# A change to a kernel

A Trainium2 kernel in raw Bass. Each change is traced through the code before it is run; then its result is given, and at the end why.

## The inputs

From the reference program:

~~~python
kernel_name = 'mk_conv_preact_d4_conv_nchw64_r2_ce2bee'
~~~

The reference program's inputs, by name, type and shape:

~~~text
x: float32 [4, 32, 96, 96]
L0_conv_w_qkv: float32 [96, 32]
L0_conv_rel_h: float32 [1, 14, 1, 4]
L0_conv_rel_w: float32 [1, 1, 14, 4]
L1_conv_offset_w: float32 [18, 32, 3, 3]
L1_conv_offset_b: float32 [18]
L1_conv_mask_w: float32 [9, 32, 3, 3]
L1_conv_mask_b: float32 [9]
L1_conv_dcn_w: float32 [32, 32, 3, 3]
L2_conv_w1: float32 [32, 32, 16, 16, 2]
L2_conv_w2: float32 [32, 32, 16, 16, 2]
L2_conv_lin1_w: float32 [1024, 128]
L2_conv_lin1_b: float32 [128]
L2_conv_lin2_w: float32 [128, 32]
L2_conv_lin2_b: float32 [32]
L3_conv_w_hidden: float32 [192, 32, 1, 1]
L3_conv_b_hidden: float32 [192]
L3_conv_w_dw: float32 [192, 1, 3, 3]
L3_conv_b_dw: float32 [192]
L3_conv_w_out: float32 [32, 64, 1, 1]
L3_conv_b_out: float32 [32]
~~~

## The kernel

This version passes the check below. Parts that the changes do not touch are left out, as marked.

~~~python
from contextlib import ExitStack, contextmanager
import numpy as np
import concourse.bass as bass
from concourse import mybir
F=mybir.dt.float32; ALU=mybir.AluOpType; ACT=mybir.ActivationFunctionType; AX=mybir.AxisListType
B, C, H, W = 4, 32, 96, 96
P = B * C
NPIX = H * W
ds = bass.ds
XPARTS = 6
@contextmanager
def when(eng, flag):
# ... lines 13 to 15 left out
        with eng.If(eng.value_load(flag, min_val=0, max_val=1) > 0):
            yield
def stage_norm(nc, name, x_sb, xpad, pad, far=None, x_dram=None, loads=(), zeroed=None, blocks=()):
# ... lines 19 to 21 left out
        agg = ctx.enter_context(nc.sbuf_tensor(name + "_agg", [P, 8], F))
# ... lines 23 to 30 left out
        block = ctx.enter_context(nc.Block())
        mean, var, std, rstd, t = (agg[:, k:k + 1] for k in range(5))
        @block.gpsimd
        def _(pool):
            with when(pool, far):
                if zeroed is not None:
                    nc.gpsimd.memset(zeroed, 0.0).then_inc(zeros_done, 1)
                nc.gpsimd.memset(xpad[:, 0:pad, :], 0.0)
                nc.gpsimd.memset(xpad[:, H + pad:, :], 0.0)
                nc.gpsimd.memset(xpad[:, pad:H + pad, 0:pad], 0.0)
                nc.gpsimd.memset(xpad[:, pad:H + pad, W + pad:wide], 0.0)
# ... lines 42 to 82 left out
        def _(act):
            with when(act, far):
                act.wait_ge(var_ready, 1)
                nc.scalar.activation(std, var, ACT.Sqrt).then_inc(root_ready, 1)
# ... lines 87 to 110 left out
        sb = lambda n, s, dt=F: outer.enter_context(nc.sbuf_tensor("at_" + n, s, dt))
# ... lines 112 to 118 left out
        ident = sb("ident", [P, P])
# ... lines 120 to 134 left out
            def _(sp):
                with sp.Fori(0, NROW // 2) as i:
                    for s in range(2):
                        sp.wait_ge(queries_out, i * 4 + (2 * s + 2))
                        sp.dma_start(q_dram[:, ds(i * 2 + s, 1), :, :].rearrange("p y x q -> p (y x) q"), qrow[s][:, :, :]).then_inc(stored[s], 16)
                for g in range(NVG):
                    sp.wait_ge(values_out, g + 1)
                    sp.dma_start(v_dram[g * VGROUP:(g + 1) * VGROUP, :].rearrange("(a p) c -> p a c", a=4), vrow[g % 2][:, :, :]).then_inc(stored[g % 2], 16)
                for s in range(2):
                    sp.wait_ge(stored[s], 16 * (NROW // 2 + (NVG + 1 - s) // 2))
            @block.vector
            def _(dve):
                nc.vector.tensor_scalar(relhw[:, :, :], relc[:, :].unsqueeze(2).broadcast_to([P, WIN, WIN]),
                                        half[:, 0:1], None, ALU.mult).then_inc(keys_out, 1)
                dve.wait_ge(keys_out, 1)
                nc.vector.scalar_tensor_tensor(relhw[:, :, :], relc[:, :].unsqueeze(1).broadcast_to([P, WIN, WIN]),
                                               half[:, 1:2], relhw[:, :, :], ALU.mult, ALU.add)
                with dve.Fori(0, KROWS // 2) as i:
                    for s in range(2):
                        dve.wait_ge(keys_done, i * 2 + s + 1)
                        nc.vector.tensor_copy(kp[:, ds(i * 6 + 3 * s, 3), :],
                                              ps[s][:, 0:3 * PADDED].rearrange("p (r c) -> p r c", r=3)).then_inc(keys_out, 1)
# ... lines 157 to 416 left out
        ident=np.eye(P, dtype=np.float32))
I32 = mybir.dt.int32
U32 = mybir.dt.uint32
TAPS = 9
# ... lines 421 to 423 left out
EDGE = 2
# ... lines 425 to 429 left out
def stage_deform_far(nc, x_sb, convw, biasr, coord, base_ix, dcn, ident_d, xn_d, table, x_save, far):
    with ExitStack() as ctx:
        restored = ctx.enter_context(nc.semaphore("df_restored"))
        block = ctx.enter_context(nc.Block())
        @block.sync
        def _(sp):
            with when(sp, far):
                sp.dma_start(x_sb[:, :], x_save).then_inc(restored, 16)
                sp.wait_ge(restored, 16)
    LOADS = 16 * 3 * B
    with ExitStack() as outer:
        sb = lambda n, s, dt=F: outer.enter_context(nc.sbuf_tensor("df_" + n, s, dt))
        ident = sb("ident", [P, P])
        wc = sb("wc", [3 * C, 3, 27])
        wd = sb("wd", [P, TAPS, C])
        base = sb("base", [P, UNITS, 2, TAPS])
        bias = sb("bias", [P, 27])
# ... lines 447 to 487 left out
            def _(pool):
                with when(pool, far):
                    nc.gpsimd.memset(zeros[:, :], 0.0).then_inc(zeros_ready, 1)
                    pool.wait_ge(loaded, 16 * 6)
                    nc.gpsimd.tensor_tensor(base[:, :, :, :].rearrange("p u a k -> p u (a k)"), base[:, :, :, :].rearrange("p u a k -> p u (a k)"),
                                            bias[:, 0:18].unsqueeze(1).broadcast_to([P, UNITS, 18]), ALU.add)
# ... lines 494 to 535 left out
                    def turn(g, s):
                        wait(pe, rows_ready, g, 1, 1)
                        wait(pe, staged, g, 1, -1)
                        for y in range(GROWS + 1):
                            o = y * P
                            mm = nc.tensor.transpose(ps[s][0:TX, o // 512, o % 512:o % 512 + P], rows[s][:, y, :], ident[:, :])
                        mm.then_inc(turned, 1)
# ... lines 543 to 548 left out
        with ExitStack() as ctx:
            sem = lambda n: ctx.enter_context(nc.semaphore("df_" + n))
            sbc = lambda n, s, dt=F: ctx.enter_context(nc.sbuf_tensor("df_" + n, s, dt))
            psum = lambda n, s: ctx.enter_context(nc.psum_tensor("df_" + n, s, F))
# ... lines 553 to 569 left out
            conv_done, conv_read, logit_ready, mask_ready, chain = sem("conv_done"), sem("conv_read"), sem("logit_ready"), sem("mask_ready"), sem("chain")
# ... lines 571 to 598 left out
            def _(pe):
                with when(pe, far):
# ... lines 601 to 611 left out
                    def turn(s, u):
                        wait(pe, weighted, s, UNITS, u + 1)
                        wait(pe, turned_sb, s, UNITS, u)
                        for k in range(TAPS):
                            mm = nc.tensor.transpose(tps[:, k // 4, P * (k % 4):P * (k % 4) + P], gat[u % RING][:, k, :, :], ident[:, :])
                        mm.then_inc(turned, 1)
# ... lines 618 to 668 left out
            def _(dve):
                with when(dve, far):
                    STEPS = 13
                    def coords(s, i):
# ... lines 673 to 679 left out
                        for h in range(2):
                            u0 = 12 * h
                            conv = cps[h][:, 0:324].rearrange("p (u o) -> p u o", u=12)
# ... lines 683 to 721 left out
def host_l1(ow, ob, mw, mb, dw):
    wk = np.concatenate([ow[0::2], ow[1::2], mw], 0)
    convw = np.ascontiguousarray(wk.transpose(3, 1, 2, 0).reshape(3 * C, 3, 27))
    bias = np.tile(np.concatenate([ob[0::2], ob[1::2], mb]), (P, 1))
    dcn = np.tile(dw.reshape(C, C, 9).transpose(1, 2, 0), (4, 1, 1))
# ... lines 727 to 736 left out
    return dict(convw=convw, bias=np.ascontiguousarray(bias), coord=coord, ixb=ixb, dcn=np.ascontiguousarray(dcn))
F16 = mybir.dt.float16
DR = 4
DPX = DR * W
DTILES = H // DR
HBW = 4
DBW = 2 * HBW
NBLK = W // DBW
PER = 3
DSTEPS = NBLK // PER
PX = DR * HBW
# ... lines 748 to 768 stand in the diff
        root_ready = ctx.enter_context(nc.semaphore(name + "_root_ready"))
        step_done = ctx.enter_context(nc.semaphore(name + "_step_done"))
        const_in = ctx.enter_context(nc.semaphore(name + "_const_in"))
        block = ctx.enter_context(nc.Block())
        mean, var, std, rstd, t = (agg[:, k:k + 1] for k in range(5))
        @block.sync
        def _(sp):
# ... lines 776 to 781 stand in the diff
                nc.vector.bn_stats(stats[:, k, :], x_sb[:, k * 512:(k + 1) * 512]).then_inc(step_done, 1)
            dve.wait_ge(step_done, 18)
            nc.vector.bn_aggr(agg[:, 0:2], stats[:, :, :]).then_inc(step_done, 1)
# ... lines 785 to 787 left out
            nc.vector.reciprocal(rstd, std).then_inc(step_done, 1)
            dve.wait_ge(step_done, 20)
            nc.vector.tensor_tensor(t, rstd, rstd, ALU.mult).then_inc(step_done, 1)
            dve.wait_ge(step_done, 21)
            nc.vector.tensor_tensor(t, t, var, ALU.mult).then_inc(step_done, 1)
            dve.wait_ge(step_done, 22)
            nc.vector.tensor_scalar(t, t, -0.5, 1.5, ALU.mult, ALU.add).then_inc(step_done, 1)
            dve.wait_ge(step_done, 23)
            nc.vector.tensor_tensor(rstd, rstd, t, ALU.mult).then_inc(step_done, 1)
        @block.scalar
# ... lines 798 to 830 stand in the diff
        split = sb("split", [NROWS, 2, 3, DPX], F16)
        mix = [[sb(f"mix{i}_{b}", [PATCH, COLS]) for b in range(B)] for i in range(2)]
        sampled = [sb(f"sampled{i}", [P, TAPS, 2, NBLK * PX]) for i in range(2)]
        least = sb("least", [P, DTILES])
        lowest = sb("lowest", [P, 2])
        bottom = sb("bottom", [1, 1])
        mps = [psum(f"mps{b}", [P, 512]) for b in range(B)]
# ... lines 838 to 845 stand in the diff
        corners_out, stack_in = sem("corners_out"), sem("stack_in")
# ... lines 847 to 885 stand in the diff
                side = (DR + 4) * REACH
                sp.dma_start(patch[j % 2][0:side, :, :].rearrange("p k n -> p (k n)"),
                             rows[:, :, 0:NBLK, :].rearrange("r q k n -> (r q) (k n)")).then_inc(patch_in[j % 2], 16)
                for i in range(2):
                    sp.dma_start(patch[j % 2][side + i * side // 2:side + (i + 1) * side // 2, :, :].rearrange("p k n -> p (k n)"),
# ... lines 891 to 904 stand in the diff
                    sp.wait_ge(stack_in, 32 * (j - 1))
                sp.dma_start(corner_d[j % 2, :, :], split[:, :, :, :].rearrange("p h s n -> p (h s n)")).then_inc(corners_out, 16)
            def load_stack(j):
# ... lines 908 to 912 left out
                for h in range(2):
                    sp.dma_start(stack[j % 2][DATA // 2 * h:DATA // 2 * (h + 1), :, :, :, :].rearrange("p b t k n -> p (b t) (k n)"),
                                 corner_d[j % 2, :, :].rearrange("(g r) (e n) -> (r e) g n", r=3, n=DPX)[:, :, DPX // 2 * h:DPX // 2 * (h + 1)]).then_inc(stack_in, 16)
            def save(t):
# ... lines 917 to 980 stand in the diff
                if g >= 1:
                    pe.wait_ge(pixrow_ready, g)
# ... lines 983 to 989 stand in the diff
                if k == 0:
                    pe.wait_ge(stack_in, 32 * (t + 1))
                for b in range(B):
# ... lines 993 to 997 left out
                    nc.tensor.matmul(mps[b][:, 0:COLS], selw[:, :], stack[t % 2][:, b, :, PER * k:PER * k + PER, :].rearrange("p t k n -> p k t n"), start=True, stop=True).then_inc(mix_done, 1)
            def sample(s):
# ... lines 1000 to 1006 left out
                side, n = PATCH // 2, TAPS * PX
# ... lines 1008 to 1050 stand in the diff
        def _(act):
            def bias_maps(j):
                act.wait_ge(conv_done, j + 1)
                if j >= 2:
                    act.wait_ge(map_out, 16 * B * (j - 1))
# ... lines 1056 to 1082 stand in the diff
                if j >= 1:
                    act.wait_ge(corners_out, 16 * j)
                nc.scalar.copy(split[:, 0, :, :], corner[:, :, :]).then_inc(high_ready, 1)
# ... lines 1086 to 1090 left out
            def prepare(j, part):
# ... lines 1092 to 1097 left out
                if part == 2:
                    distance_x(j, 1)
                    distance_x(j, 2)
                if part == 3:
                    hats_x(j)
            bias_maps(0)
            prepare(0, 0)
# ... lines 1105 to 1148 stand in the diff
                rest(j)
# ... lines 1150 to 1167 stand in the diff
            def relu(s, b):
                dve.wait_ge(mix_done, B * s + b + 1)
# ... lines 1170 to 1172 left out
            def keep(s, h):
                t, k = divmod(s, DSTEPS)
# ... lines 1175 to 1177 left out
                nc.vector.tensor_copy(sampled[t % 2][:, :, h, PER * PX * k:PER * PX * (k + 1)].rearrange("p t (k n) -> p t k n", k=PER),
                                      sps[h][:, 0:COLS].rearrange("p (k t n) -> p t k n", k=PER, t=TAPS)).then_inc(mix_dve, 1)
            def residual(t):
                dve.wait_ge(contracted, t + 1)
                dve.wait_ge(saved, 16 * (t + 1))
                for h in range(2):
                    xv = x_sb[:, t * DPX:t * DPX + DPX].rearrange("p (r k h c) -> p h k r c", r=DR, k=NBLK, h=2)[:, h, :, :, :]
                    half = ops[:, DPX // 2 * h:DPX // 2 * (h + 1)].rearrange("p (k r c) -> p k r c", k=NBLK, r=DR)
                    nc.vector.tensor_tensor(xv, xv, half, ALU.add).then_inc(added, 1)
            for g in range(3):
# ... lines 1188 to 1201 stand in the diff
                for k in range(DSTEPS):
                    s = DSTEPS * t + k
# ... lines 1204 to 1217 stand in the diff
            dve.wait_ge(least_ready, DTILES)
            nc.vector.tensor_reduce(lowest[:, 0:1], least[:, :], AX.X, ALU.max).then_inc(least_ready, 1)
            dve.wait_ge(least_ready, DTILES + 1)
            nc.vector.tensor_scalar(lowest[:, 1:2], lowest[:, 0:1], cap[:, 0:1], None, ALU.min).then_inc(least_ready, 1)
            dve.wait_ge(conv_done, DTILES + 1)
            nc.vector.tensor_reduce(bottom[:, :], cps[0:1, 0:P], AX.X, ALU.max).then_inc(least_ready, 1)
            dve.wait_ge(least_ready, DTILES + 3)
# ... lines 1225 to 1241 stand in the diff
    r = np.where(p < side, p // REACH, u // HBW)
    q = np.where(p < side, p % REACH, HBW * ((p - side) // (side // 2)) + u % HBW)
    sel = np.zeros((STACK, PATCH), np.float16)
# ... lines 1245 to 1252 left out
    bars = np.zeros((STACK - DATA, B, TAPS, NBLK, DR, HBW), np.float16)
    at = np.arange(HBW)
    for e in range(DR + 4):
        off = e - at[None, :] - ty[:, None]
        bars[e] = np.where((off < 0) | (off > 2), -BARRIER, 0)[None, :, None, :, None]
    for e in range(REACH):
        off = e - at[None, :] - tx[:, None]
        bars[DR + 4 + e] = np.where((off < 0) | (off > 2), -BARRIER, 0)[None, :, None, None, :]
    shifts = np.zeros((B, TAPS, 3, 7), np.float32)
    for rho in range(3):
        for c in range(3):
# ... lines 1264 to 1271 stand in the diff
FW = 2 * KY + 2 * M2
NG = 4
# ... lines 1274 to 1277 left out
def stage_fourier(nc, x_sb, fw_d, fh_d, ch_d, ih_d, iw_d, w1, w2, lin1, b1, lin2, b2, ident_d):
    with ExitStack() as outer:
        sb = lambda n, s, dt=F: outer.enter_context(nc.sbuf_tensor("fo_" + n, s, dt))
        ident = sb("ident", [P, P])
# ... lines 1282 to 1298 left out
        with ExitStack() as ctx:
            sem = lambda n: ctx.enter_context(nc.semaphore("ff_" + n))
            sbc = lambda n, s, dt=F: ctx.enter_context(nc.sbuf_tensor("ff_" + n, s, dt))
            psum = lambda n, s: ctx.enter_context(nc.psum_tensor("ff_" + n, s, F))
            stats = sbc("stats", [P, 18, 6])
            agg = sbc("agg", [P, 8])
            rows = [sbc(f"rows{i}", [P, LRows, W]) for i in range(2)]
# ... lines 1306 to 1310 left out
            rows_ready, turned, xt_ready, y_done, y_sb = sem("rows_ready"), sem("turned"), sem("xt_ready"), sem("y_done"), sem("y_sb")
            yturned, yt_sb, z_done, z_sb = sem("yturned"), sem("yt_sb"), sem("z_done"), sem("z_sb")
            block = ctx.enter_context(nc.Block())
            mean, var, std, rstd, t = (agg[:, k:k + 1] for k in range(5))
            G8 = H // LRows
            @block.sync
            def _(sp):
                loads = [(ident[:, :], ident_d), (fw[:, :], fw_d), (fh[:, :, :], fh_d), (ch[:, :, :], ch_d), (ih[:, :], ih_d),
# ... lines 1319 to 1335 left out
            def _(dve):
# ... lines 1337 to 1353 left out
                def normalise(g, s):
                    wait(dve, turned, g, 1, -1)
                    nc.vector.tensor_scalar(rows[s][:, :, :].rearrange("p r c -> p (r c)"), x_sb[:, ds(g * (LRows * W), LRows * W)],
                                            mean, rstd, ALU.subtract, ALU.mult).then_inc(rows_ready, 1)
# ... lines 1358 to 1393 left out
            def _(pe):
                pe.wait_ge(loaded_first, 64)
                def turn(g, s):
                    wait(pe, rows_ready, g, 1, 1)
                    wait(pe, xt_ready, g, 1, -1)
                    for r in range(LRows):
                        mm = nc.tensor.transpose(tps[s][0:W, r // 4, P * (r % 4):P * (r % 4) + P], rows[s][:, r, :], ident[:, :])
                    mm.then_inc(turned, 1)
# ... lines 1402 to 1442 left out
        with ExitStack() as ctx:
            sem = lambda n: ctx.enter_context(nc.semaphore("fb_" + n))
            sbc = lambda n, s, dt=F: ctx.enter_context(nc.sbuf_tensor("fb_" + n, s, dt))
            psum = lambda n, s: ctx.enter_context(nc.psum_tensor("fb_" + n, s, F))
# ... lines 1447 to 1463 left out
            zeroed, zstaged, mix_begun = sem("zeroed"), sem("zstaged"), sem("mix_begun")
            block = ctx.enter_context(nc.Block())
            @block.sync
            def _(sp):
                sp.wait_ge(o_sb, NG * GX)
                for b in range(B):
                    sp.dma_start(z[C * b:C * b + C, :, :, :].rearrange("i k y r -> i (k y r)"),
                                 o[:, b, :, :, :].rearrange("i q k y -> i (q k y)")).then_inc(moved, 16)
                sp.wait_ge(moved, 16 * B)
            @block.gpsimd
            def _(pool):
                for i in range(2):
                    nc.gpsimd.memset(zst[i][:, :, :, :, :, :], 0.0).then_inc(zeroed, 1)
# ... lines 1477 to 1575 left out
                def turn(q):
                    if q >= 2:
                        pe.wait_ge(gt_sb, q - 1)
                    nc.tensor.transpose(tps[q % 2][:, 0:P], g[:, 4 * q:4 * q + 4, :, :].rearrange("p h y r -> p (h y r)"), ident[:, :]).then_inc(gturned, 1)
# ... lines 1580 to 1614 left out
    ky = np.arange(KY)
# ... lines 1616 to 1620 left out
    kx = np.concatenate([np.arange(16), np.arange(H - 16, H)])
# ... lines 1622 to 1648 left out
def stage_fftconv(nc, x_sb, whid, wdw, bdw, wout, bout, ones_d, dft_d, out):
    with ExitStack() as outer:
        sb = lambda n, s, dt=F: outer.enter_context(nc.sbuf_tensor("fc_" + n, s, dt))
# ... lines 1652 to 1661 left out
        with ExitStack() as ctx:
            sem = lambda n: ctx.enter_context(nc.semaphore("fc_" + n))
            sbc = lambda n, s, dt=F: ctx.enter_context(nc.sbuf_tensor("fc_" + n, s, dt))
            psum = lambda n, s: ctx.enter_context(nc.psum_tensor("fc_" + n, s, F))
# ... lines 1666 to 1714 left out
            def _(pool):
                def combine(s, j):
                    m = j % 2
                    wait(pool, mul_done, s, NPP, j + 1)
                    wait(pool, back_done, s, NPP, j - 1)
                    nc.gpsimd.tensor_tensor(spo[m][:, :, :], prod[m][:, 0, :, :], prod[m][:, 1, :, :], ALU.add).then_inc(comb_done, 1)
                def body(s, i, n, first, last):
                    for j in range(NPP):
                        combine(s, j)
                strips(pool, body)
# ... lines 1725 to 1795 left out
            def _(pe):
                def rows(i, b, at, n):
# ... lines 1798 to 1864 left out
def host_l3(wh, bh, wd, bdw, wo, bo):
    wh, wd = wh.reshape(192, C), wd.reshape(192, 3, 3)
# ... lines 1867 to 1886 left out
    return dict(whid=whid, wdw=wdw, bdw=bd, wout=wout, bout=np.tile(bo, 4)[:, None], ones=ones.reshape(3, B, -1),
                dft=np.ascontiguousarray(z.transpose(1, 0, 2)).astype(np.float32))
def program(nc, a, out):
    dram = lambda n, s, dt=F: nc.dram_tensor(n, s, dt, kind="Internal").ap()
    with ExitStack() as ctx:
        x_sb = ctx.enter_context(nc.sbuf_tensor("x_sb", [P, NPIX], F))
        stage_attention(nc, a["x"], x_sb, a["wqkvT"], a["rel"], a["halves"], a["headmask"], a["ident"],
                        dram("attention_queries", [P, NROW, NROW, Q64]), dram("attention_values", [VROWS, P]))
# ... lines 1895 to 1902 stand in the diff
        stage_fourier(nc, x_sb, a["fw"], a["fh"], a["ch"], a["ih"], a["iw"], a["w1"], a["w2"],
                      a["lin1"], a["b1"], a["lin2"], a["b2"], a["ident"])
        stage_fftconv(nc, x_sb, a["whid"], a["wdw"], a["bdw"], a["wout"], a["bout"], a["ones"], a["dft"], out)
# ... lines 1906 to 1926 left out
~~~

## The check

Each version is built for the chip and then run in the instruction-level simulator with its race detector on. The run must end, and the outputs must be finite and agree with the reference within bounds. A version can fail by a data race, a semaphore race, a deadlock, NaN or inf, wrong values, a read of memory that it has not written, or a refusal by the build. The simulator fills memory that was never written with NaN and refuses most reads of bytes that still belong to an earlier tile.

## Change 1, to the kernel above

~~~diff
--- before.py
+++ after.py
@@ -748,21 +748,24 @@
 COLS = PER * TAPS * PX
 REACH = HBW + 4
 PATCH = 2 * (DR + 4) * REACH
-IROWS, ICOLS = H + 2 * EDGE + 1, W + 2 * EDGE
 PROWS, PBLK = H + 2 * EDGE, NBLK + 1
+RCOLS = REACH * PBLK
+XCOLS = W + 2 * EDGE
+RGROUPS = 6
+RROWS = RGROUPS * DR
 NROWS = TAPS * B * 3
 DATA = 36
 STACK = DATA + DR + 4 + REACH
 UNIT = 32.0
 BARRIER = 4.0
-CRING = 3
-HATS = 15
+HATS = 16
 NSTEP = DTILES * DSTEPS
+TAP_ORDER = (3, 4, 0, 1, 2, 6, 7, 8, 5)
 def relu_count(s, b):
     return b + 1 if s == 0 else 4 * s - 1 + b
 def kept_count(s, h):
     return 4 * s + 5 + h if s + 1 < NSTEP else 4 * s + 3 + h
-def stage_stats(nc, name, x_sb, agg, loads):
+def stage_stats(nc, name, x_sb, agg, loads, zeros):
     with ExitStack() as ctx:
         stats = ctx.enter_context(nc.sbuf_tensor(name + "_stats", [P, 18, 6], F))
         var_ready = ctx.enter_context(nc.semaphore(name + "_var_ready"))
@@ -776,6 +779,10 @@
             for to, source in loads:
                 sp.dma_start(to, source).then_inc(const_in, 16)
             sp.wait_ge(const_in, 16 * len(loads))
+        @block.gpsimd
+        def _(pool):
+            for tile in zeros:
+                nc.gpsimd.memset(tile, 0.0)
         @block.vector
         def _(dve):
             for k in range(18):
@@ -798,33 +805,32 @@
         def _(act):
             act.wait_ge(var_ready, 1)
             nc.scalar.activation(std, var, ACT.Sqrt).then_inc(root_ready, 1)
-def stage_deform_near(nc, x_sb, convw, convb, sel, bars, dcn, shifts, caps, ident_d, image, pixels, map_d, corner_d, x_save, far):
+def stage_deform_near(nc, x_sb, convw, convb, sel, bars, dcn, shifts, caps, ident_d, pixels, map_d, corner_d, x_save, far):
     with ExitStack() as ctx:
         sb = lambda n, s, dt=F: ctx.enter_context(nc.sbuf_tensor("dn_" + n, s, dt))
         sem = lambda n: ctx.enter_context(nc.semaphore("dn_" + n))
         psum = lambda n, s: ctx.enter_context(nc.psum_tensor("dn_" + n, s, F))
         agg = sb("agg", [P, 8])
-        wconv = sb("wconv", [3 * C, 3, C])
+        wconv = sb("wconv", [P, TAPS, C])
         bconv = sb("bconv", [P, 1])
         selw = sb("selw", [STACK, PATCH], F16)
-        wd = sb("wd", [P, TAPS, P])
+        wd = sb("wd", [P, TAPS, C])
         shift = sb("shift", [NROWS, 7])
         cap = sb("cap", [P, 1])
         ident = sb("ident", [P, P])
         stack = [sb(f"stack{i}", [STACK, B, TAPS, NBLK, PX], F16) for i in range(2)]
-        stage_stats(nc, "gn1", x_sb, agg,
+        ring = sb("ring", [P, RROWS, RCOLS])
+        border = sb("border", [P, EDGE * REACH * PBLK])
+        stage_stats(nc, "gn1", x_sb, agg, zeros=(ring[:, :, :], border[:, :]),
                     loads=((wconv[:, :, :], convw), (bconv[:, :], convb), (selw[:, :], sel), (shift[:, :], shifts), (cap[:, :], caps),
                            (wd[:, :, :], dcn), (ident[:, :], ident_d),
                            *((stack[i][DATA:STACK, :, :, :, :].rearrange("p b t k n -> p (b t k n)"), bars) for i in range(2))))
         mean, rstd = agg[:, 0:1], agg[:, 3:4]
-        chunk = [sb(f"chunk{i}", [P, DR, ICOLS]) for i in range(CRING)]
-        border = sb("border", [P, 3, ICOLS])
-        slab = [sb(f"slab{i}", [3 * C, B, DR, ICOLS]) for i in range(2)]
         maps = [sb(f"maps{i}", [P, 2, NBLK * PX]) for i in range(2)]
-        pixrow = [sb(f"pixrow{i}", [ICOLS, DR, P]) for i in range(2)]
+        pixrow = [sb(f"pixrow{i}", [XCOLS, DR, P]) for i in range(2)]
         patch = [sb(f"patch{i}", [PATCH, NBLK, P]) for i in range(2)]
-        offs = sb("offs", [NROWS, 3, DPX])
-        hat_y, off_x, mask = (offs[:, a, :] for a in range(3))
+        offs = sb("offs", [NROWS, 2, 3, DPX // 2])
+        hat_y, off_x, mask = (offs[:, :, a, :] for a in range(3))
         hat_x = sb("hat_x", [NROWS, 3, DPX])
         scaled = sb("scaled", [NROWS, DPX])
         corner = sb("corner", [NROWS, 3, DPX])
@@ -838,8 +844,7 @@
         sps = [psum(f"sps{h}", [P, 512]) for h in range(2)]
         ops = psum("ops", [P, 512])
         cps = psum("cps", [P, 512])
-        zeroed, chunk_ready, saved = sem("zeroed"), sem("chunk_ready"), sem("saved")
-        image_out, slab_in = [sem(f"image_out{i}") for i in range(2)], [sem(f"slab_in{i}") for i in range(2)]
+        chunk_ready, saved = sem("chunk_ready"), sem("saved")
         pixels_out, patch_in = [sem(f"pixels_out{i}") for i in range(2)], [sem(f"patch_in{i}") for i in range(2)]
         conv_done, maps_ready, map_out, rep_in = sem("conv_done"), sem("maps_ready"), sem("map_out"), sem("rep_in")
         hats_ready, corner_ready, high_ready, least_ready = sem("hats_ready"), sem("corner_ready"), sem("high_ready"), sem("least_ready")
@@ -847,39 +852,23 @@
         turned, pixrow_ready = sem("turned"), sem("pixrow_ready")
         mix_done, mix_dve, mix_act = sem("mix_done"), sem("mix_dve"), sem("mix_act")
         sample_done, contracted, added = sem("sample_done"), sem("contracted"), sem("added")
+        conv_half, contract_half = sem("conv_half"), sem("contract_half")
         block = ctx.enter_context(nc.Block())
-        def stored(eng, sems, each, g):
-            eng.wait_ge(sems[g % 2], each * (g // 2 + 1) + (32 if g % 2 == 0 else 0))
+        def stored(eng, g):
+            eng.wait_ge(pixels_out[g % 2], 16 * (DR + 1) * (g // 2 + 1) + (32 if g % 2 == 0 else 0))
         @block.sync
         def _(sp):
-            def store_image(g):
-                sp.wait_ge(chunk_ready, g + 1)
-                if g >= 2:
-                    stored(sp, image_out, 16, g - 2)
-                o = (EDGE + DR * g) * ICOLS
-                sp.dma_start(image[:, o:o + DR * ICOLS], chunk[g % CRING][:, :, :].rearrange("p r c -> p (r c)")).then_inc(image_out[g % 2], 16)
-            def load_slab(j):
-                for g in range(j, min(j + 2, DTILES)):
-                    stored(sp, image_out, 16, g)
-                if j >= 2:
-                    sp.wait_ge(conv_done, j - 1)
-                for ky in range(3):
-                    o = (DR * j + ky + EDGE - 1) * ICOLS
-                    sp.dma_start(slab[j % 2][C * ky:C * ky + C, :, :, :].rearrange("p b r c -> p b (r c)"),
-                                 image.rearrange("(b c) n -> c b n", b=B)[:, :, o:o + DR * ICOLS]).then_inc(slab_in[j % 2], 16)
             def store_pixels(g):
                 sp.wait_ge(pixrow_ready, g + 1)
                 if g >= 2:
-                    stored(sp, pixels_out, 80, g - 2)
-                for r in range(DR):
-                    sp.dma_start(pixels[DR * g + EDGE + r, :, 0:NBLK, :].rearrange("q k n -> k q n"),
-                                 pixrow[g % 2][0:W, r, :]).then_inc(pixels_out[g % 2], 16)
+                    stored(sp, g - 2)
                 o = DR * g + EDGE
-                sp.dma_start(pixels[o:o + DR, 0:2 * EDGE, NBLK, :].rearrange("r q n -> q r n"),
-                             pixrow[g % 2][W:ICOLS, :, :]).then_inc(pixels_out[g % 2], 16)
+                for i in range(DR):
+                    sp.dma_start(pixels[o + i, :, 0:NBLK, :].rearrange("q k n -> k q n"), pixrow[g % 2][0:W, i, :]).then_inc(pixels_out[g % 2], 16)
+                sp.dma_start(pixels[o:o + DR, 0:2 * EDGE, NBLK, :].rearrange("r q n -> q r n"), pixrow[g % 2][W:XCOLS, :, :]).then_inc(pixels_out[g % 2], 16)
             def load_patch(j):
                 for g in range(j, min(j + 2, DTILES)):
-                    stored(sp, pixels_out, 80, g)
+                    stored(sp, g)
                 if j >= 2:
                     sp.wait_ge(sample_done, DSTEPS * (j - 1))
                 rows = pixels[DR * j:DR * j + DR + 4, :, :, :]
@@ -891,14 +880,17 @@
                                  rows[:, HBW * (1 - i):HBW * (2 - i), i:NBLK + i, :].rearrange("r q k n -> r q (k n)")).then_inc(patch_in[j % 2], 16)
             def store_maps(j):
                 sp.wait_ge(maps_ready, 2 * j + 2)
-                for b in range(B):
-                    sp.dma_start(map_d[j % 2, b, :, :], maps[j % 2][C * b:C * b + 27, :, :].rearrange("p h n -> p (h n)")).then_inc(map_out, 16)
+                for c in range(B):
+                    sp.dma_start(map_d[j % 2, :, c, :, :].rearrange("h m n -> m h n"), maps[j % 2][C * c:C * c + 27, :, :]).then_inc(map_out, 16)
             def load_maps(j):
                 sp.wait_ge(map_out, 16 * B * (j + 1))
                 if j >= 1:
-                    sp.wait_ge(corner_ready, 3 * j - 1)
-                sp.dma_start(offs[:, :, :].rearrange("p a n -> p (a n)"),
-                             map_d[j % 2, :, :, :].rearrange("b (k a) n -> (b k) (a n)", a=3).unsqueeze(1).broadcast_to([B * TAPS, 3, 3 * DPX])).then_inc(rep_in, 16)
+                    sp.wait_ge(hats_ready, HATS * j - 1)
+                    sp.wait_ge(corner_ready, 3 * j - 2)
+                for h, c, b, n in ((0, 0, 0, B), (1, 1, 0, B - 1), (1, 0, B - 1, 1)):
+                    sp.dma_start(offs[3 * TAPS * b:3 * TAPS * (b + n), h, :, :].rearrange("p a n -> p (a n)"),
+                                 map_d[j % 2, h, c:c + n, :, :].rearrange("b (k a) n -> (b k) (a n)", a=3).unsqueeze(1).broadcast_to([n * TAPS, 3, 3 * DPX // 2])
+                                 ).then_inc(rep_in, 16)
             def store_corners(j):
                 sp.wait_ge(corner_ready, 3 * j + 3)
                 if j >= 2:
@@ -917,64 +909,62 @@
                 if t >= 1:
                     sp.wait_ge(saved, 16 * t)
                 sp.dma_start(x_save[:, t * DPX:(t + 1) * DPX], x_sb[:, t * DPX:(t + 1) * DPX]).then_inc(saved, 16)
-            sp.wait_ge(zeroed, 1 + 2 * CRING)
-            store_image(0)
-            store_image(1)
-            sp.dma_start(image[:, 0:EDGE * ICOLS], border[:, 0:EDGE, :].rearrange("p r c -> p (r c)")).then_inc(image_out[0], 16)
-            sp.dma_start(image[:, (H + EDGE) * ICOLS:IROWS * ICOLS], border[:, :, :].rearrange("p r c -> p (r c)")).then_inc(image_out[0], 16)
-            load_slab(0)
-            store_image(2)
-            load_slab(1)
             for y in (0, H + EDGE):
-                sp.dma_start(pixels[y:y + EDGE, :, :, :].rearrange("r q k n -> (r q k n)").rearrange("(p n) -> p n", p=P),
-                             border[:, :, :].rearrange("p r c -> p (r c)")[:, 0:EDGE * REACH * PBLK]).then_inc(pixels_out[0], 16)
+                sp.dma_start(pixels[y:y + EDGE, :, :, :].rearrange("r q k n -> (r q k n)").rearrange("(p n) -> p n", p=P), border[:, :]).then_inc(pixels_out[0], 16)
+            store_pixels(0)
             store_maps(0)
             load_maps(0)
-            store_pixels(0)
             store_pixels(1)
-            store_image(3)
+            load_patch(0)
             store_maps(1)
-            load_patch(0)
-            load_slab(2)
             load_maps(1)
             store_corners(0)
             load_stack(0)
             store_pixels(2)
-            store_image(4)
+            store_maps(2)
+            load_maps(2)
+            store_corners(1)
+            store_maps(3)
             store_pixels(3)
-            store_maps(2)
-            load_slab(3)
-            load_maps(2)
-            store_image(5)
             for t in range(DTILES):
                 if t + 1 < DTILES:
-                    store_corners(t + 1)
-                    load_patch(t + 1)
-                if t + 1 < DTILES:
                     load_stack(t + 1)
-                if t + 4 < DTILES:
-                    load_slab(t + 4)
-                save(t)
-                if t + 3 < DTILES:
-                    store_maps(t + 3)
-                if t + 6 < DTILES:
-                    store_image(t + 6)
                 if t + 3 < DTILES:
                     load_maps(t + 3)
+                if t + 1 < DTILES:
+                    load_patch(t + 1)
                 if t + 4 < DTILES:
                     store_pixels(t + 4)
+                save(t)
+                if t + 4 < DTILES:
+                    store_maps(t + 4)
+                if t + 2 < DTILES:
+                    store_corners(t + 2)
         @block.tensor
         def _(pe):
-            def conv(j, kx):
-                if kx == 0:
-                    pe.wait_ge(slab_in[j % 2], 48 * (j // 2 + 1))
+            def conv(j, u):
+                h, i = divmod(u, TAPS)
+                tap = TAP_ORDER[i]
+                ky, kx = divmod(tap, 3)
+                if u == 0:
+                    pe.wait_ge(chunk_ready, j + 2)
                     if j >= 1:
                         pe.wait_ge(maps_ready, 2 * j)
-                    pe.wait_ge(pixrow_ready, j + 2 if j < 3 else min(j + 1, DTILES))
-                for b in range(B):
-                    mm = nc.tensor.matmul(cps[C * b:C * b + C, 0:DPX], wconv[:, kx, :], slab[j % 2][:, b, :, kx + 1:kx + 1 + W],
-                                          start=(kx == 0), stop=(kx == 2))
-                if kx == 2:
+                    pe.wait_ge(pixrow_ready, min(j + 2, 4) if j < 4 else j + 1)
+                if u == TAPS:
+                    pe.wait_ge(conv_half, j + 1)
+                first = (DR * j + ky - 1) % RROWS
+                n = min(DR, RROWS - first)
+                for at, row, rows in ((0, first, n), (n, 0, DR - n)):
+                    if rows > 0:
+                        for b in range(B):
+                            c, o = (b + h) % B, EDGE - 1 + kx + HBW * h
+                            out = cps[C * c:C * c + C, DPX // 2 * h + W // 2 * at:DPX // 2 * h + W // 2 * (at + rows)]
+                            part = ring[C * b:C * b + C, row:row + rows, o:o + W].rearrange("p r (k q) -> p r k q", q=DBW)[:, :, :, 0:HBW]
+                            mm = nc.tensor.matmul(out, wconv[C * b:C * b + C, tap, :], part, start=(i == 0), stop=(i == TAPS - 1))
+                if u == TAPS - 1:
+                    mm.then_inc(conv_half, 1)
+                if u == 2 * TAPS - 1:
                     mm.then_inc(conv_done, 1)
             def turn(g):
                 pe.wait_ge(chunk_ready, g + 1)
@@ -983,7 +973,7 @@
                 if g >= 2:
                     pe.wait_ge(maps_ready, 2 * g if g >= 4 else 2 * g - 2)
                 for r in range(DR):
-                    mm = nc.tensor.transpose(cps[0:ICOLS, P * r:P * r + P], chunk[g % CRING][:, r, :], ident[:, :])
+                    mm = nc.tensor.transpose(cps[0:XCOLS, P * r:P * r + P], ring[:, DR * (g % RGROUPS) + r, 0:XCOLS], ident[:, :])
                 mm.then_inc(turned, 1)
             def spread(s):
                 t, k = divmod(s, DSTEPS)
@@ -1008,43 +998,56 @@
                 for i in range(PER):
                     for b in range(B):
                         for h in range(2):
-                            mm = nc.tensor.matmul(sps[h][C * b:C * b + C, n * i:n * i + n], patch[t % 2][side * h:side * h + side, PER * k + i, C * b:C * b + C],
+                            c = (b + h) % B
+                            mm = nc.tensor.matmul(sps[h][C * c:C * c + C, n * i:n * i + n], patch[t % 2][side * h:side * h + side, PER * k + i, C * b:C * b + C],
                                                   mix[s % 2][b][side * h:side * h + side, n * i:n * i + n], start=True, stop=True)
                 mm.then_inc(sample_done, 1)
-            def contract(t, k):
-                if k == 0:
+            def contract(t, u):
+                h, tap = 1 - u // TAPS, u % TAPS
+                if u == 0:
                     pe.wait_ge(mix_dve, kept_count(DSTEPS * t + DSTEPS - 1, 1))
                     if t >= 1:
                         pe.wait_ge(added, 2 * t)
-                mm = nc.tensor.matmul(ops[:, 0:DPX], wd[:, k, :], sampled[t % 2][:, k, :, :].rearrange("p h n -> p (h n)"), start=(k == 0), stop=(k == TAPS - 1))
-                if k == TAPS - 1:
+                if u == TAPS:
+                    pe.wait_ge(contract_half, t + 1)
+                for b in range(B):
+                    c = (b + h) % B
+                    mm = nc.tensor.matmul(ops[C * b:C * b + C, DPX // 2 * h:DPX // 2 * (h + 1)], wd[C * c:C * c + C, tap, :], sampled[t % 2][C * c:C * c + C, tap, h, :],
+                                          start=(tap == 0), stop=(tap == TAPS - 1))
+                if u == TAPS - 1:
+                    mm.then_inc(contract_half, 1)
+                if u == 2 * TAPS - 1:
                     mm.then_inc(contracted, 1)
             turn(0)
             turn(1)
-            for kx in range(3):
-                conv(0, kx)
+            for u in range(2 * TAPS):
+                conv(0, u)
             turn(2)
-            for kx in range(3):
-                conv(1, kx)
+            for u in range(2 * TAPS):
+                conv(1, u)
             turn(3)
-            for kx in range(3):
-                conv(2, kx)
+            for j in (2, 3):
+                for u in range(2 * TAPS):
+                    conv(j, u)
+            turn(4)
+            for u in range(2 * TAPS):
+                conv(4, u)
             spread(0)
             for t in range(DTILES + 1):
                 for k in range(DSTEPS):
                     s = DSTEPS * t + k
                     if s + 1 < NSTEP:
                         spread(s + 1)
-                    if t + 3 < DTILES:
-                        for kx in ((0, 1), (2,), (), ())[k]:
-                            conv(t + 3, kx)
-                    if k == 2 and t + 4 < DTILES:
-                        turn(t + 4)
-                    if t >= 1:
-                        for tap in ((), (0, 1), (2, 3, 4), (5, 6, 7, 8))[k]:
-                            contract(t - 1, tap)
+                    if k >= 1:
+                        for u in range(6 * k - 6, 6 * k):
+                            if t + 5 < DTILES:
+                                conv(t + 5, u)
+                            if t >= 1:
+                                contract(t - 1, u)
                     if t < DTILES:
                         sample(s)
+                    if k == 0 and t + 5 < DTILES:
+                        turn(t + 5)
             pe.wait_ge(least_ready, DTILES + 2)
             nc.tensor.transpose(cps[0:1, 0:P], lowest[:, 1:2], ident[:, :]).then_inc(conv_done, 1)
         @block.scalar
@@ -1056,27 +1059,32 @@
                     act.wait_ge(least_ready, j - 1)
                 for h in range(2):
                     nc.scalar.activation(maps[j % 2][:, h, :].rearrange("p (k r c) -> p k r c", k=NBLK, r=DR),
-                                         cps[:, 0:DPX].rearrange("p (r k h c) -> p h k r c", r=DR, k=NBLK, h=2)[:, h, :, :, :],
+                                         cps[:, 0:DPX].rearrange("p (h r k c) -> p h k r c", r=DR, k=NBLK, h=2)[:, h, :, :, :],
                                          ACT.Identity, bias=bconv[:, 0:1]).then_inc(maps_ready, 1)
             def distance_y(j):
-                act.wait_ge(rep_in, 16 * (j + 1))
-                rows = hat_y.rearrange("p (m r c) -> p m r c", r=DR, c=HBW)
-                for c in range(3):
-                    part = rows[:, :, c:DR:3, :]
+                act.wait_ge(rep_in, 48 * (j + 1))
+                rows = hat_y.rearrange("p h (k r c) -> p h k r c", r=DR, c=HBW)
+                for h in range(2):
+                    part = rows[:, h, :, 0:DR:3, :]
+                    nc.scalar.activation(part, part, ACT.Abs, bias=shift[:, 0:1], scale=UNIT).then_inc(hats_ready, 1)
+                for c in (1, 2):
+                    part = rows[:, :, :, c, :]
                     nc.scalar.activation(part, part, ACT.Abs, bias=shift[:, c:c + 1], scale=UNIT).then_inc(hats_ready, 1)
             def masks(j):
                 nc.scalar.activation(mask, mask, ACT.Sigmoid).then_inc(hats_ready, 1)
             def hats_y(j):
-                act.wait_ge(hats_ready, HATS * j + 3)
+                act.wait_ge(hats_ready, HATS * j + 4)
                 nc.scalar.activation(hat_y, hat_y, ACT.Relu, bias=shift[:, 6:7], scale=-1.0).then_inc(hats_ready, 1)
             def distance_x(j, q):
-                source = off_x.rearrange("p (m c) -> p m c", c=HBW)[:, :, q:HBW:3]
+                if q == 0 and j >= 1:
+                    act.wait_ge(corner_ready, 3 * j - 1)
+                source = off_x.rearrange("p h (m c) -> p h m c", c=HBW)[:, :, :, q:HBW:3]
                 for e in range(3):
                     c = 3 + (e - q) % 3
-                    nc.scalar.activation(hat_x[:, e, :].rearrange("p (m c) -> p m c", c=HBW)[:, :, q:HBW:3], source,
+                    nc.scalar.activation(hat_x[:, e, :].rearrange("p (h m c) -> p h m c", h=2, c=HBW)[:, :, :, q:HBW:3], source,
                                          ACT.Abs, bias=shift[:, c:c + 1], scale=UNIT).then_inc(hats_ready, 1)
             def hats_x(j):
-                act.wait_ge(hats_ready, HATS * j + 14)
+                act.wait_ge(hats_ready, HATS * j + 15)
                 nc.scalar.activation(hat_x[:, :, :], hat_x[:, :, :], ACT.Relu, bias=shift[:, 6:7], scale=-1.0).then_inc(hats_ready, 1)
             def high(j):
                 act.wait_ge(corner_ready, 3 * j + 2)
@@ -1105,44 +1113,46 @@
             bias_maps(1)
             for part in range(1, 4):
                 prepare(0, part)
+            bias_maps(2)
+            prepare(1, 0)
             high(0)
-            bias_maps(2)
-            for part in range(4):
+            for part in range(1, 4):
                 prepare(1, part)
+            bias_maps(3)
+            prepare(2, 0)
             high(1)
+            prepare(2, 1)
+            prepare(2, 2)
             for b in (2, 3):
                 relu(0, b)
             for t in range(DTILES):
                 for k in range(DSTEPS):
                     s = DSTEPS * t + k
+                    if k == 0 and t + 4 < DTILES:
+                        bias_maps(t + 4)
                     if s + 1 < NSTEP:
                         for b in (2, 3):
                             relu(s + 1, b)
-                    if k == 1 and t + 3 < DTILES:
-                        bias_maps(t + 3)
-                    if t + 2 < DTILES:
-                        for part in ((0, 1), (2,), (3,), ())[k]:
-                            prepare(t + 2, part)
-                        if k == 3:
-                            high(t + 2)
+                    if k == 0 and t + 2 < DTILES:
+                        prepare(t + 2, 3)
+                    if k >= 1 and t + 3 < DTILES:
+                        prepare(t + 3, k - 1)
+                    if k == 2 and t + 2 < DTILES:
+                        high(t + 2)
         @block.gpsimd
         def _(pool):
             def scale(j):
-                pool.wait_ge(hats_ready, HATS * j + 5)
+                pool.wait_ge(hats_ready, HATS * j + 6)
                 if j >= 1:
                     pool.wait_ge(corner_ready, 3 * j - 1)
-                nc.gpsimd.tensor_tensor(scaled[:, :], hat_y, mask, ALU.mult).then_inc(corner_ready, 1)
+                nc.gpsimd.tensor_tensor(scaled[:, :].rearrange("p (h n) -> p h n", h=2), hat_y, mask, ALU.mult).then_inc(corner_ready, 1)
             def corners(j):
-                pool.wait_ge(hats_ready, HATS * j + 15)
+                pool.wait_ge(hats_ready, HATS * j + 16)
                 pool.wait_ge(corner_ready, 3 * j + 1)
                 nc.gpsimd.tensor_tensor(corner[:, :, :], hat_x[:, :, :], scaled[:, :].unsqueeze(1).broadcast_to([NROWS, 3, DPX]), ALU.mult).then_inc(corner_ready, 1)
             def rest(j):
                 pool.wait_ge(high_ready, j + 1)
                 nc.gpsimd.tensor_tensor(split[:, 1, :, :], corner[:, :, :], split[:, 0, :, :], ALU.subtract).then_inc(corner_ready, 1)
-            nc.gpsimd.memset(border[:, :, :], 0.0).then_inc(zeroed, 1)
-            for i in range(CRING):
-                nc.gpsimd.memset(chunk[i][:, :, 0:EDGE], 0.0).then_inc(zeroed, 1)
-                nc.gpsimd.memset(chunk[i][:, :, W + EDGE:], 0.0).then_inc(zeroed, 1)
             for j in range(DTILES):
                 scale(j)
                 corners(j)
@@ -1150,18 +1160,21 @@
         @block.vector
         def _(dve):
             def normalise(g):
-                if g == 0:
-                    dve.wait_ge(zeroed, 1 + 2 * CRING)
-                if g >= CRING:
-                    stored(dve, image_out, 16, g - CRING)
-                    dve.wait_ge(turned, g - CRING + 1)
-                nc.vector.tensor_scalar(chunk[g % CRING][:, :, EDGE:EDGE + W], x_sb[:, DPX * g:DPX * (g + 1)].rearrange("p (h w) -> p h w", h=DR),
-                                        mean, rstd, ALU.subtract, ALU.mult).then_inc(chunk_ready, 1)
+                if g >= RGROUPS - 1:
+                    dve.wait_ge(conv_done, g - RGROUPS + 2)
+                if g >= RGROUPS:
+                    dve.wait_ge(turned, g - RGROUPS + 1)
+                first = DR * (g % RGROUPS)
+                if g == DTILES:
+                    nc.vector.memset(ring[:, first, :], 0.0).then_inc(chunk_ready, 1)
+                else:
+                    nc.vector.tensor_scalar(ring[:, first:first + DR, EDGE:EDGE + W], x_sb[:, DPX * g:DPX * (g + 1)].rearrange("p (h w) -> p h w", h=DR),
+                                            mean, rstd, ALU.subtract, ALU.mult).then_inc(chunk_ready, 1)
             def keep_rows(g):
                 dve.wait_ge(turned, g + 1)
                 if g >= 2:
-                    stored(dve, pixels_out, 80, g - 2)
-                nc.vector.tensor_copy(pixrow[g % 2][:, :, :].rearrange("p r n -> p (r n)"), cps[0:ICOLS, :]).then_inc(pixrow_ready, 1)
+                    stored(dve, g - 2)
+                nc.vector.tensor_copy(pixrow[g % 2][:, :, :].rearrange("p r n -> p (r n)"), cps[0:XCOLS, :]).then_inc(pixrow_ready, 1)
             def largest(j):
                 dve.wait_ge(maps_ready, 2 * j + 2)
                 nc.vector.tensor_reduce(least[:, j:j + 1], maps[j % 2][:, :, :].rearrange("p h n -> p (h n)"), AX.X, ALU.max, apply_absolute_value=True).then_inc(least_ready, 1)
@@ -1188,14 +1201,15 @@
                 normalise(g)
             keep_rows(0)
             keep_rows(1)
-            normalise(3)
-            normalise(4)
+            for g in range(3, 5):
+                normalise(g)
             keep_rows(2)
-            normalise(5)
             keep_rows(3)
-            largest(0)
-            largest(1)
-            largest(2)
+            for g in range(5, 7):
+                normalise(g)
+            for j in range(4):
+                largest(j)
+            keep_rows(4)
             for b in range(2):
                 relu(0, b)
             for t in range(DTILES):
@@ -1204,14 +1218,14 @@
                     if s + 1 < NSTEP:
                         for b in range(2):
                             relu(s + 1, b)
-                    if k == 1 and t + 6 < DTILES:
-                        normalise(t + 6)
-                    if k == 2 and t + 4 < DTILES:
-                        keep_rows(t + 4)
-                    if k == 3 and t + 3 < DTILES:
-                        largest(t + 3)
+                    if k == 1 and t + 4 < DTILES:
+                        largest(t + 4)
+                    if k == 2 and t + 7 <= DTILES:
+                        normalise(t + 7)
                     for h in range(2):
                         keep(s, h)
+                    if k == 0 and t + 5 < DTILES:
+                        keep_rows(t + 5)
                     if k == 3 and t >= 1:
                         residual(t - 1)
             residual(DTILES - 1)
@@ -1225,17 +1239,13 @@
             nc.vector.tensor_scalar(far, bottom[:, :], 1.0, None, ALU.is_ge)
 def host_l1d(ow, ob, mw, mb, dw):
     w3 = np.stack([ow[0::2], ow[1::2], mw], 1).reshape(27, C, 3, 3)
-    convw = np.zeros((3, C, 3, C), np.float32)
-    convw[:, :, :, 0:27] = w3.transpose(2, 1, 3, 0)
+    convw = np.zeros((C, TAPS, C), np.float32)
+    convw[:, :, 0:27] = w3.reshape(27, C, TAPS).transpose(1, 2, 0)
     bias = np.zeros((B, C), np.float32)
     bias[:, 0:27] = np.stack([ob[0::2], ob[1::2], mb], 1).reshape(27)
     caps = np.zeros((B, C), np.float32)
     caps[:, 0:27:3] = 2
     caps[:, 1:27:3] = 2
-    taps = dw.reshape(C, C, TAPS)
-    wd = np.zeros((B, C, TAPS, B, C), np.float32)
-    for b in range(B):
-        wd[b, :, :, b, :] = taps.transpose(1, 2, 0)
     p = np.arange(PATCH)
     side = PATCH // 2
     u = (p - side) % (side // 2)
@@ -1264,8 +1274,8 @@
             shifts[:, :, rho, c] = -(((rho - c - ty) % 3) - 1)[None, :]
             shifts[:, :, rho, 3 + c] = -(((c - tx) % 3) - 1)[None, :]
     shifts[:, :, :, 6] = 1
-    return dict(convw=convw.reshape(3 * C, 3, C), convb=bias.reshape(P, 1), caps=caps.reshape(P, 1), sel=sel, bars=bars.reshape(STACK - DATA, -1),
-                dcnbd=wd.reshape(P, TAPS, P), shifts=UNIT * shifts.reshape(NROWS, 7))
+    return dict(convw=np.tile(convw, (B, 1, 1)), convb=bias.reshape(P, 1), caps=caps.reshape(P, 1), sel=sel, bars=bars.reshape(STACK - DATA, -1),
+                shifts=UNIT * shifts.reshape(NROWS, 7))
 KX, KY = 32, 16
 M1 = M2 = 4
 L1_IN, HIDN = C * M1 * M2 * 2, 128
@@ -1895,8 +1905,8 @@
         with ExitStack() as deform:
             x_save = dram("deform_save", [P, NPIX])
             far = deform.enter_context(nc.sbuf_tensor("far", [1, 1], I32))[:, :]
-            stage_deform_near(nc, x_sb, a["near_convw"], a["near_convb"], a["near_sel"], a["near_bars"], a["near_dcnbd"], a["near_shifts"], a["near_caps"],
-                              a["ident"], dram("near_image", [P, IROWS * ICOLS]), dram("near_pixels", [PROWS, REACH, PBLK, P]), dram("near_maps", [2, B, 3 * TAPS, DPX]),
+            stage_deform_near(nc, x_sb, a["near_convw"], a["near_convb"], a["near_sel"], a["near_bars"], a["dcn"], a["near_shifts"], a["near_caps"],
+                              a["ident"], dram("near_pixels", [PROWS, REACH, PBLK, P]), dram("near_maps", [2, 2, B, 3 * TAPS, DPX // 2]),
                               dram("near_corners", [2, NROWS, 6 * DPX], F16), x_save, far)
             stage_deform_far(nc, x_sb, a["convw"], a["bias"], a["coord"], a["ixb"], a["dcn"], a["ident"],
                              dram("deform_image", [P, TY, TY]), dram("deform_table", [1 + B * TROWS * TX, ENTRY]), x_save, far)
~~~

### Trace

1. Hunks in order.
   - Constants: CRING goes, HATS 15→16, RROWS=24, RCOLS=8*13=104, XCOLS=100, TAP_ORDER.
   - stage_stats gains a gpsimd zeroing block.
   - Buffers: chunk, slab and image go; `ring` [P,24,104], `border` [P,208], wconv [P,9,32], wd [P,9,32] and offs [108,2,3,192] come.
   - Semaphores: zeroed, image_out and slab_in go; conv_half and contract_half come.
   - SP: map stores and loads are split by half, and its order changes.
   - PE: conv has 18 units in `cps`, turn reads ring, sample rotates quadrants, contract has 18 units in `ops`.
   - ACT: half-wise APs, new waits, new order. Pool: counts. DVE: ring normalise and order. Host: convw is tiled and dcnbd dropped.

2. Space and first writes. Chunk (4800 B), slab (12800), old border (1200) and 3456 of wd leave; ring (9984), border (832) and 768 of wconv arrive. The footprint shrinks. Ring and border are zeroed by the Pool block inside stage_stats, whose Block closes before the near stage's Block begins. Normalise's `tensor_scalar` writes only columns 2:98, so the padding stays zero. The removed `zeroed` has no remaining printed wait.

3. Does conv index the ring correctly? Columns: o=1+kx+4h, at most 7, and o+96=103≤104. Taking 4 of every 8 gives x=8k+4h+c shifted by kx-1, as needed. Rows: j=0, ky=0 gives first=23, n=1, then rows 0..2. Row 23 must still be zero: normalise(5) waits `conv_done` 1. j=6, ky=0 also reads row 23, now group 5's last row. j=23, ky=2 gives first=93%24=21, n=3, then row 0; normalise(24) clears row 0 and conv(23) waits `chunk_ready` 25. Every row is right.

4. Is a ring slot overwritten early? Normalise(g) replaces group g-6, read by convs g-7, g-6, g-5 and turn(g-6). It waits conv_done g-4 and turned g-5. For g=6 that is 2 and 1; for g=24 it is 20 and 19. Both cover all readers.

5. A wrapped tap issues two matmuls per quadrant. If both carried start=True, the second would clear the first's written-bits and the next tap would overwrite. The starting tap is TAP_ORDER[0]=3, ky=1, first=4j%24, a multiple of 4, so n=4 and there is only one piece. Later taps have start=False on bits already set. Half h=1 starts after h=0 is complete; start clears bits, not data, so half 0 survives.

6. PSUM collisions between row tiles. Conv row tile b writes quadrant (b+h)%4; within one half the quadrants are disjoint. The Trainium skill's PSUM page measures the TensorE collision for different row tiles in one bank × quadrant, though it also quotes a vendor sentence that says the whole bank. Across halves quadrant c changes its row tile, and `pe.wait_ge(conv_half, j + 1)` separates them. The next conv waits maps_ready 2j. Contract does the same with contract_half and `added`. Sample keeps rows 64h in bank sps[h]. The wider vendor reading remains a small doubt.

7. cps sharing. Order: turns 0,1, conv0, turn2, conv1, turn3, conv2, conv3, turn4, conv4. turn(2) waits maps_ready 2, turn(3) 4, turn(4) 8, turn(5) 10: each covers the reads of the conv before it. Conv pixrow waits are 2,3,4,4,5,6: each covers the last turn's evacuation.

8. Batch rotation. Half 1 of batch b sits at c=(b+1)%4. load_maps takes c=1..3 to b=0..2 and c=0 to b=3, destination rows 0:81 and 81:108; half 0 fills 0:108. Contract reads sampled at c with matching wd rows and writes quadrant b, restoring the batch order for residual. Bias and caps repeat per batch. `dcn` is [128,9,32] as (cin,tap,cout), the layout wd needs.

9. Counts. Hats per tile: 2+2+1+1+9+1=16. hats_y waits +4, scale +6, hats_x +15, corners +16. rep_in adds 48 per load, matching 48*(j+1). load_maps(j) waits hats 16j-1 (all distance_x reads) and corner_ready 3j-2 (scale). It no longer protects hat_x from corners(j-1), but distance_x with q==0 waits 3j-1. The body of prepare for parts 0 and 1 is left out; the counts fit distance_y, masks, then hats_y, distance_x(0).

10. DRAM reuse and shared DMA semaphores. store_maps(j) follows load_maps(j-1), whose hats wait implies load_maps(j-2) landed. Store j-1 is issued only after map_out 64(j-1), so bias_maps' wait cannot be filled early. pixels_out: store g waits for the full total of g-2; even slots include 32 from the borders. load_stack(t+1) is issued before store_corners(t+2), so corner counts do not mix; five lines of load_stack are left out.

11. Deadlock, prologue. Could DVE `keep_rows(4)` block? It needs turned 5 (turn(4), maps_ready 8, bias_maps(3)) and store_pixels(2). bias_maps(3) follows prepare(1,*) on ACT and needs least_ready 2; largest(1) comes earlier on DVE, after normalise(6) at conv_done 2. store_pixels(2) follows load_stack(0), hence high(0), hence load_maps(1), already issued. prepare(2,0) needs load_maps(2): scale(1) after rest(0), with high(0) done. No cycle.

12. Loop. At t=0, turn(5) needs bias_maps(4), which ACT issues before relu(1,·); keep_rows(5) follows at k=0; conv(5) runs at k≥1. load_maps(3) needs hats 47 from prepare(2,2) and scale(2) behind high(1). high(2) follows prepare(3,1), which waits corners(2), fed by prepare(2,3) at k=0. Middle, t=10: bias_maps(14) needs conv(14) from t=9 and largest(12) from t=8. Last: conv(23) at t=18 needs normalise(24) from t=17. Contract(23) at t=24 covers u=0..17 through k=1..3, before residual(23).

13. Operand legality. ACT views have three free dims at most: rows[:,h,:,0:4:3,:], off_x's h,m,c, and cps k,r,c. The matmul moving AP has r,k,c. Start partitions are 0/32/64/96. Map DMA shapes match at [27,2,192].

14. Weighing: no fault found. The riskiest access is the second conv half into a quadrant last written by another row tile, closed by `pe.wait_ge(conv_half, j + 1)`; next is the wrapped tap's start flag, closed by TAP_ORDER starting at tap 3. The forecast is that the check passes, with residual doubt over bank-wide row-tile rules and the left-out lines.

Verdict before the run: it passes the check (chance of passing: 85 in 100).

### Result

The version passed the check. It also gave the right result on a Trainium2 chip.

## Why change 1 passed

A near version failed with a data race:

~~~text
PsumBankConflict: PSUM bank conflict (core 0): PE WRITE(dn_cps) and the earlier PE WRITE(dn_cps) both use PSUM bank 7, partitions 32-63, and nothing orders them: the earlier instruction is PE instruction #4760 and engine PE is only synchronized with PE instructions through #4758. PSUM collision: two Tensor Engine matmuls from different row tiles (stationary operands at SBUF partitions 0 and 32, tiling mode 32x32) write the same PSUM bank quadrant (partitions 32-63 and 32-63) without ordering. The PE array runs different row tiles of one tiling mode concurrently; on trn2 this is NRT error 1004 (PSUM_COLLISION) at 4 or more fp32 columns per matmul and silently wrong sums at 1-2 columns.
[cut]
~~~

From that version to this one (the hunks that bear on the fault; 9 others are left out):

~~~diff
--- before.py
+++ after.py
@@ -761,4 +761,5 @@
 HATS = 16
 NSTEP = DTILES * DSTEPS
+TAP_ORDER = (3, 4, 0, 1, 2, 6, 7, 8, 5)
 def relu_count(s, b):
     return b + 1 if s == 0 else 4 * s - 1 + b
@@ -852,4 +853,5 @@
         mix_done, mix_dve, mix_act = sem("mix_done"), sem("mix_dve"), sem("mix_act")
         sample_done, contracted, added = sem("sample_done"), sem("contracted"), sem("added")
+        conv_half, contract_half = sem("conv_half"), sem("contract_half")
         block = ctx.enter_context(nc.Block())
         def stored(eng, g):
@@ -940,11 +943,15 @@
         @block.tensor
         def _(pe):
-            def conv(j, tap):
+            def conv(j, u):
+                h, i = divmod(u, TAPS)
+                tap = TAP_ORDER[i]
                 ky, kx = divmod(tap, 3)
-                if tap == 0:
+                if u == 0:
                     pe.wait_ge(chunk_ready, j + 2)
                     if j >= 1:
                         pe.wait_ge(maps_ready, 2 * j)
-                    pe.wait_ge(pixrow_ready, min(j + 2, 4) if j < 4 else j)
+                    pe.wait_ge(pixrow_ready, min(j + 2, 4) if j < 4 else j + 1)
+                if u == TAPS:
+                    pe.wait_ge(conv_half, j + 1)
                 first = (DR * j + ky - 1) % RROWS
                 n = min(DR, RROWS - first)
@@ -952,10 +959,11 @@
                     if rows > 0:
                         for b in range(B):
-                            for h in range(2):
-                                c, o = (b + h) % B, EDGE - 1 + kx + HBW * h
-                                out = cps[C * c:C * c + C, DPX // 2 * h + W // 2 * at:DPX // 2 * h + W // 2 * (at + rows)]
-                                part = ring[C * b:C * b + C, row:row + rows, o:o + W].rearrange("p r (k q) -> p r k q", q=DBW)[:, :, :, 0:HBW]
-                                mm = nc.tensor.matmul(out, wconv[C * b:C * b + C, tap, :], part, start=(tap == 0), stop=(tap == TAPS - 1))
-                if tap == TAPS - 1:
+                            c, o = (b + h) % B, EDGE - 1 + kx + HBW * h
+                            out = cps[C * c:C * c + C, DPX // 2 * h + W // 2 * at:DPX // 2 * h + W // 2 * (at + rows)]
+                            part = ring[C * b:C * b + C, row:row + rows, o:o + W].rearrange("p r (k q) -> p r k q", q=DBW)[:, :, :, 0:HBW]
+                            mm = nc.tensor.matmul(out, wconv[C * b:C * b + C, tap, :], part, start=(i == 0), stop=(i == TAPS - 1))
+                if u == TAPS - 1:
+                    mm.then_inc(conv_half, 1)
+                if u == 2 * TAPS - 1:
                     mm.then_inc(conv_done, 1)
             def turn(g):
@@ -995,27 +1003,34 @@
                                                   mix[s % 2][b][side * h:side * h + side, n * i:n * i + n], start=True, stop=True)
                 mm.then_inc(sample_done, 1)
-            def contract(t, k):
-                if k == 0:
+            def contract(t, u):
+                h, tap = 1 - u // TAPS, u % TAPS
+                if u == 0:
                     pe.wait_ge(mix_dve, kept_count(DSTEPS * t + DSTEPS - 1, 1))
                     if t >= 1:
                         pe.wait_ge(added, 2 * t)
+                if u == TAPS:
+                    pe.wait_ge(contract_half, t + 1)
                 for b in range(B):
-                    for h in range(2):
-                        c = (b + h) % B
-                        mm = nc.tensor.matmul(ops[C * b:C * b + C, DPX // 2 * h:DPX // 2 * (h + 1)], wd[C * c:C * c + C, k, :], sampled[t % 2][C * c:C * c + C, k, h, :],
-                                              start=(k == 0), stop=(k == TAPS - 1))
-                if k == TAPS - 1:
+                    c = (b + h) % B
+                    mm = nc.tensor.matmul(ops[C * b:C * b + C, DPX // 2 * h:DPX // 2 * (h + 1)], wd[C * c:C * c + C, tap, :], sampled[t % 2][C * c:C * c + C, tap, h, :],
+                                          start=(tap == 0), stop=(tap == TAPS - 1))
+                if u == TAPS - 1:
+                    mm.then_inc(contract_half, 1)
+                if u == 2 * TAPS - 1:
                     mm.then_inc(contracted, 1)
             turn(0)
             turn(1)
-            for tap in range(TAPS):
-                conv(0, tap)
+            for u in range(2 * TAPS):
+                conv(0, u)
             turn(2)
-            for tap in range(TAPS):
-                conv(1, tap)
+            for u in range(2 * TAPS):
+                conv(1, u)
             turn(3)
             for j in (2, 3):
-                for tap in range(TAPS):
-                    conv(j, tap)
+                for u in range(2 * TAPS):
+                    conv(j, u)
+            turn(4)
+            for u in range(2 * TAPS):
+                conv(4, u)
             spread(0)
             for t in range(DTILES + 1):
@@ -1024,14 +1039,14 @@
                     if s + 1 < NSTEP:
                         spread(s + 1)
-                    if t + 4 < DTILES:
-                        for tap in (range(0, 6), range(6, 9), (), ())[k]:
-                            conv(t + 4, tap)
-                    if k == 3 and t + 4 < DTILES:
-                        turn(t + 4)
-                    if t >= 1:
-                        for tap in ((), range(0, 3), range(3, 7), range(7, 9))[k]:
-                            contract(t - 1, tap)
+                    if k >= 1:
+                        for u in range(6 * k - 6, 6 * k):
+                            if t + 5 < DTILES:
+                                conv(t + 5, u)
+                            if t >= 1:
+                                contract(t - 1, u)
                     if t < DTILES:
                         sample(s)
+                    if k == 0 and t + 5 < DTILES:
+                        turn(t + 5)
             pe.wait_ge(least_ready, DTILES + 2)
             nc.tensor.transpose(cps[0:1, 0:P], lowest[:, 1:2], ident[:, :]).then_inc(conv_done, 1)
~~~

The easiest place to break is the batch rotation `c = (b + h) % B`. Quadrant c of `cps` receives half 0 from row tile c and half 1 from row tile c-1. The Trainium skill's PSUM page states the deciding rule, and the message repeats it: TensorE writes from different row tiles of one tiling mode into one bank × quadrant collide unless ordered.

The near version ran `for h in range(2)` inside `for b in range(B)`. The message names stationary partitions 0 and 32 and output partitions 32-63 in `dn_cps`. The pair is likely (b=0, h=1) and (b=1, h=0), both with c=1.

The new version issues all nine taps of one half, with disjoint quadrants for the four batches. It signals with `mm.then_inc(conv_half, 1)` and waits at `pe.wait_ge(conv_half, j + 1)` before the other half. `contract_half` does the same in `ops`. Across tiles, `pe.wait_ge(maps_ready, 2 * j)` and `pe.wait_ge(added, 2 * t)` order the writes.

By the code and the PSUM page, the near order also had accumulation faults (not run). In the first tap, b=1's `start=True` would clear the bits of quadrant 1 that b=0 had just set. The wrapped tap 0 started in two pieces. Finishing one half first, and starting `TAP_ORDER` at tap 3, whose `first` is a multiple of 4, removes both.

The trace in hindsight. The forecast was right. Step 6 decided it: it named the row-tile collision and closed it with `pe.wait_ge(conv_half, j + 1)`, the ordering that the near version lacked. Step 5 closed the separate start-flag risk. Recounted values that hold include 16 hat increments per tile, conv's `pixrow_ready` waits 2, 3, 4, 4, 5, 6, `first` = 21 for tile 23 with ky=2, and the ring waits 20 and 19 at g=24.

Step 6's doubt about a bank-wide rule is answered for this kernel: both the checker and the chip's result agree with separation per quadrant. Steps 9 and 10 partly rested on left-out lines of `prepare` and `load_stack`; the pass shows no fault there.

To carry over. When matmuls are split into row tiles and the output quadrant is rotated, list the stationary start partition for each bank × quadrant and, within one tiling mode, require a completion wait or an explicit drain wherever it changes. Check also that at most one piece of each accumulation per bank × quadrant carries `start=True`, and that `start=True` is never issued while another accumulation in the same bank × quadrant is unfinished.
